# A change to a kernel

A Trainium2 kernel in raw Bass. Each change is traced through the code before it is run; then its result is given, and at the end why.

## The inputs

From the reference program:

~~~python
kernel_name = 'mk_decoder_preln_d2_seqx_r4_5f9f77'
~~~

The reference program's inputs, by name, type and shape:

~~~text
x: float32 [8, 112, 512]
ctx_2048: float32 [8, 375, 512]
mask_BxS2_ik0: int32 [8, 375]
mask_BxS2_bk0: bool [8, 375]
L0_attn_wq: float32 [512, 512]
L0_attn_bq: float32 [512]
L0_attn_wk: float32 [512, 512]
L0_attn_bk: float32 [512]
L0_attn_wv: float32 [512, 512]
L0_attn_bv: float32 [512]
L0_attn_wo: float32 [512, 512]
L0_attn_bo: float32 [512]
L0_xattn_Wq: float32 [512, 512]
L0_xattn_bq: float32 [512]
L0_xattn_Wk: float32 [512, 512]
L0_xattn_bk: float32 [512]
L0_xattn_Wv: float32 [512, 512]
L0_xattn_bv: float32 [512]
L0_xattn_Wo: float32 [512, 512]
L0_xattn_bo: float32 [512]
L0_xattn_ln_gamma: float32 [512]
L0_xattn_ln_beta: float32 [512]
L0_xattn_residual_scale: float32 []
L0_ffn_ln1_w: float32 [512]
L0_ffn_ln2_w: float32 [512]
L0_ffn_Wq: float32 [512, 4096]
L0_ffn_Wk: float32 [512, 512]
L0_ffn_Wv: float32 [512, 512]
L0_ffn_Wo: float32 [4096, 512]
L0_ffn_Wr: float32 [512, 32]
L0_ffn_expert_bias: float32 [32]
L0_ffn_Wg: float32 [32, 512, 256]
L0_ffn_Wu: float32 [32, 512, 256]
L0_ffn_Wd: float32 [32, 256, 512]
L0_ffn_Wsg: float32 [512, 256]
L0_ffn_Wsu: float32 [512, 256]
L0_ffn_Wsd: float32 [256, 512]
L1_attn_Wq: float32 [512, 512]
L1_attn_Wk: float32 [512, 512]
L1_attn_Wv: float32 [512, 512]
L1_attn_Wo: float32 [512, 512]
L1_attn_learnable_bias: float32 [32, 256]
L1_attn_softmax_offset: float32 [32]
L1_xattn_norm_w: float32 [512]
L1_xattn_wq: float32 [512, 512]
L1_xattn_wk: float32 [512, 512]
L1_xattn_wv: float32 [512, 512]
L1_xattn_wo: float32 [512, 512]
L1_xattn_wg: float32 [512, 512]
L1_ffn_w_gate: float32 [2048, 512]
L1_ffn_w_up: float32 [2048, 512]
L1_ffn_w_down: float32 [512, 2048]
~~~

## The kernel

This version passes the check below. Parts that the changes do not touch are left out, as marked.

~~~python
import math
from collections import namedtuple
from contextlib import ExitStack, contextmanager
import numpy as np
import concourse.bass as bass
from concourse import mybir
F32 = mybir.dt.float32
F32R = mybir.dt.float32r
BF16 = mybir.dt.bfloat16
I32 = mybir.dt.int32
U8 = mybir.dt.uint8
ALU = mybir.AluOpType
# ... lines 13 to 15 left out
B, S, D = 8, 112, 512
KC = D // P
T = B * S
NH = 2
HB = B // NH
HT = T // NH
S2 = 375
CK = 3
CW = S2 // CK
S2P = S2 + 1
NEG = -1.0e30
ROPE_BASE = 10000.0
E_MOE, TOPK, EI = 32, 8, 256
NC = EI // P
NP_ = 3
HP = P // 2
NHALF = B * S * TOPK // HP + E_MOE - 1
NBLK = (NHALF + 1) // 2
# ... lines 34 to 40 stand in the diff
SBUF_TOP = 229344
NT = T // P
ROWS_AT = SBUF_TOP - 4 * NT * D
GATE_AT = ROWS_AT - 4 * NT * D
PAIR = 4 * 2 * D
TROWS = (T // P + 1) * P
HR = D + E_MOE
EW = 2 * KC * EI + NC * D
FFN = 2048
NG = 4
GQ = 8
PW = EW // NP_
CONSTS = {}
_at = 0
for _name, _w in (("ident", P), ("halves", 2), ("causal", S),
# ... lines 56 to 79 left out
def ring_parts(b):
    at, left = b * S % RT, S
    while left:
        now = min(left, RT - at)
        yield slice(at, at + now), slice(S - left, S - left + now)
        at, left = (at + now) % RT, left - now
# ... lines 86 to 96 left out
class Early:
# ... lines 98 to 103 left out
    def load(self, sp, loaded):
        for src, raw in zip(self.srcs, self.raws):
            sp.dma_start(raw, src).then_inc(loaded, 16)
    def split_high(self, act, loaded, hi_done):
        act.wait_ge(loaded, 16 * len(self.raws))
        for raw, hi in zip(self.raws, self.his):
            act.activation(hi, raw, ACT.Copy).then_inc(hi_done, 1)
# ... lines 111 to 117 left out
class Norm:
    def __init__(self, nc, g, name, src, kind, eps2=0.0, w=None, keep=None, rows=None, ready=0, loads=(),
# ... lines 120 to 123 left out
        sem = self.stack.enter_context(semaphores(nc, name))
# ... lines 125 to 129 left out
        self.ahead, self.first = (), None
        (self.stats_done, self.aggr_done, self.var_done, self.rstd_done, self.h_done, self.ssq_done, self.ms_done,
         self.rrms_done, self.y_done, self.tr_done, self.hi_done, self.lo_done, self.early_in, self.early_hi,
         self.early_lo) = map(sem, ("stats", "aggr", "var", "rstd", "h", "ssq", "ms", "rrms", "y", "tr", "hi", "lo",
                                    "early_in", "early_hi", "early_lo"))
    def begin(self, ctx, early, ahead=(), first=None):
        ctx.enter_context(self.stack)
        self.early, self.ahead, self.first = early, ahead, first
# ... lines 138 to 176 left out
    def lead_high(self, act, b, bank):
        act.wait_ge(self.tr_done, b + 1)
        act.activation(self.lead_parts[0][:, :, tile(b)], bank[:, :].rearrange("p (k s) -> p k s", k=KC),
                       ACT.Copy).then_inc(self.hi_done, 1)
# ... lines 181 to 184 left out
    def sync(self, sp):
# ... lines 186 to 190 left out
        for dst, src, arrived in self.ahead:
# ... lines 192 to 241 left out
    def scalar(self, act):
        g = self.g
        def transposed_high(b):
            act.wait_ge(self.tr_done, b + 1)
            act.activation(g.hT_hi[:, :, tile(b)], g.bank[b][:, :].rearrange("p (k s) -> p k s", k=KC),
                           ACT.Copy).then_inc(self.hi_done, 1)
        if self.arrived:
            pieces = len(self.early.raws)
            act.wait_ge(self.arrived, 16 * pieces)
            for b in range(NT):
                if b < pieces:
                    act.activation(self.early.his[b], self.early.raws[b], ACT.Copy).then_inc(self.early_hi, 1)
# ... lines 254 to 274 left out
def project(nc, g, norm, name, w_dram, M, out, weights, bias=None, scale=None, rope=None, value=None, also=None,
            early=None, meanwhile=None, parts=None, spill=None, needs=None,
            halve=None, attend=None):
    with ExitStack() as ctx:
        def sb(n, shape, dt=F32):
            return ctx.enter_context(nc.sbuf_tensor(f"{name}_{n}", shape, dt))
        sem = ctx.enter_context(semaphores(nc, name))
        raw, w_hi, w_lo = weights
        if also:
            also_dram, also_raw, also_all_hi, also_all_lo, also_arrived = also
            AW = also_all_hi.shape[1] // (M // 2)
            also_in, also_hi, also_lo, also_seen = map(sem, ("also_in", "also_hi", "also_lo", "also_seen"))
        if early:
            early_in, early_hi, early_lo = map(sem, ("early_in", "early_hi", "early_lo"))
        raw_in = [sem("raw_in0"), sem("raw_in1")]
        hi_done, lo_done, mm_done, out_done = map(sem, ("hi", "lo", "mm", "out"))
        top = ROWS_AT if name == "f_k" else ROWS_AT - PAIR
        if rope:
# ... lines 293 to 295 left out
            swap_done, sin_done, cos_done = map(sem, ("swap", "sin", "cos"))
        if value:
# ... lines 298 to 300 left out
            v_in, v_set, v_hi_done, v_lo_done, v_mm, v_done, part_done = map(
                sem, ("v_in", "v_set", "v_hi", "v_lo", "v_mm", "v_done", "part"))
        assert nc.sbuf_base <= top, (name, nc.sbuf_base, top)
# ... lines 304 to 319 left out
        def _(sp):
# ... lines 321 to 330 left out
            def more_also(i):
                if also and not also_arrived:
                    sp.wait_ge(also_lo, i)
                    sp.dma_start(also_raw[:, :], also_dram[:, bass.ds(i * AW, AW)]).then_inc(also_in, 16)
# ... lines 335 to 346 left out
        def _(act):
            def split_high(i, u):
                act.wait_ge(raw_in[u], 16 * i)
                act.activation(w_hi[:, u, :], raw[:, u, :], ACT.Copy).then_inc(hi_done, 1)
            def also_part(i):
                return also_raw[:, bass.ds(i * AW, AW)] if also_arrived else also_raw[:, :]
            def body(i, last):
                if value and last and not attend:
                    act.wait_ge(v_in, 16)
                    act.activation(v_hi[:, :, :], v_raw[:, :, :], ACT.Copy).then_inc(v_hi_done, 1)
                for u in range(2):
# ... lines 358 to 360 left out
                    for t in range(NH if rope and not near else 0):
# ... lines 362 to 364 left out
                        act.activation(turned[0:64, r, :], g.bank[r][64:P, 0:HT], ACT.Copy).then_inc(swap_done, 1)
                        act.activation(turned[64:P, r, :], g.bank[r][0:64, 0:HT], ACT.Copy).then_inc(swap_done, 1)
                for k in value_chunks(i):
                    act.wait_ge(v_in, 16)
                    act.activation(v_hi[:, k, :], v_raw[:, k, :], ACT.Copy).then_inc(v_hi_done, 1)
                if also:
# ... lines 371 to 374 left out
                    act.activation(also_all_hi[:, bass.ds(i * AW, AW)], also_part(i), ACT.Copy).then_inc(also_hi, 1)
# ... lines 376 to 383 left out
            if parts:
                act.wait_ge(spill[2], 16)
                for b in range(B):
                    act.wait_ge(v_mm, b + 1)
                    act.activation(parts[0](b), g.bank[4 + b % 4][0:S, :], ACT.Copy).then_inc(part_done, 1)
            if halve:
                q_half, scales = halve
                act.wait_ge(out_done, 4 + KC * NH)
                for h in range(2):
                    act.activation(q_half[:, h], out[:, 0:KC, 0:S], ACT.Copy, scale=scales[:, h:h + 1]
# ... lines 394 to 399 left out
        def _(pool):
# ... lines 401 to 412 left out
            def body(i, last):
# ... lines 414 to 427 left out
                if also:
                    pool.wait_ge(also_hi, i + 1)
                    pool.sem_inc(also_seen, 1)
                    raw_part = also_raw[:, bass.ds(i * AW, AW)] if also_arrived else also_raw[:, :]
                    pool.tensor_tensor(also_all_lo[:, bass.ds(i * AW, AW)], raw_part,
                                       also_all_hi[:, bass.ds(i * AW, AW)].bitcast(F32), ALU.subtract).then_inc(also_lo, 1)
# ... lines 434 to 483 left out
        def _(pe):
# ... lines 485 to 508 left out
            if value and not attend:
                pe.wait_ge(v_lo_done, 1)
                rows, count = (P, NT) if heads is None else (S, B)
                for b in range(count):
                    if b >= 4:
                        pe.wait_ge(v_done, b - 3)
                    now = slice(b * rows, (b + 1) * rows)
                    for k in range(KC):
                        x = mm3(pe, g.bank[4 + b % 4][0:rows, :], g.hT_hi[:, k, now],
                                g.hT_lo[:, k, now], v_hi[:, k, :], v_lo[:, k, :], k == 0, k == KC - 1)
# ... lines 519 to 523 left out
def self_attention(nc, g, block, sem, v_lo_done, out_done, all_out, halves_done, name, low, x, qT, kT, v, v_parts, heads, scale,
# ... lines 525 to 551 left out
    (wo_in, q_done, s_done, sr_done, top_done, sub_done, exp_done, t_done, pT_done, pv_done, few_done, rT_mm,
     r_done, oT_done, y_done, add_done, bo_done, sink_set) = map(sem, (
# ... lines 554 to 557 left out
    assert at[0] <= ROWS_AT - PAIR, (name, at[0])
# ... lines 559 to 601 left out
    def _(act):
        def take_q(b):
            if b >= 2:
                act.wait_ge(s_done, SG * (b - 1))
            for i in range(2):
                act.activation(q_half[b % 2][:, i], qT[:, :, b * S:(b + 1) * S], ACT.Copy,
# ... lines 608 to 611 left out
        def turned(n, j):
# ... lines 613 to 615 left out
            act.activation(pT[:, j], ps_t[j % 2][0:NK, 0:4 * S].rearrange("p (h s) -> p h s", h=4), ACT.Copy
                           ).then_inc(pT_done, 1)
        def inverses(b):
# ... lines 619 to 621 left out
            act.activation(r_T[:, :, :], ps_y[:, 0:KC * S].rearrange("p (c s) -> p c s", c=KC), ACT.Copy
# ... lines 623 to 720 left out
    def _(pe):
        def scores(n):
            b = n // SG
            now = slice(b * S, (b + 1) * S)
# ... lines 725 to 732 left out
            for r, (c, i) in enumerate(rounds(n)):
                for j in range(4):
                    q = qT[head_rows(j), c, now] if SG == 1 else q_half[b % 2][head_rows(j), i, c, :]
                    s = pe.matmul(ps_s[j][0:S, r * S:(r + 1) * S], q, kT[head_rows(j), c, now], start=True, stop=True)
# ... lines 737 to 778 left out
        def project_v(b):
            now = slice(b * S, (b + 1) * S)
            for k in range(KC):
                y = mm3(pe, v_bank(b)[0:S, :], g.hT_hi[:, k, now], g.hT_lo[:, k, now], v_parts[0][:, k, :],
# ... lines 783 to 816 left out
def cross_attention(nc, g, name, x, qT, ctx_dram, context, w_hi, w_lo, wo_dram, kind, k_bias=None, v_bias=None,
# ... lines 818 to 821 left out
    with ExitStack() as ctx:
        def sb(n, shape, dt=F32):
            return ctx.enter_context(nc.sbuf_tensor(f"{name}_{n}", shape, dt))
        sem = ctx.enter_context(semaphores(nc, name))
# ... lines 826 to 834 left out
        (wo_in, c_in, c_hi_done, c_lo_done, kv_mm, kv_done, s_done, exp_done, pv_done, r_done, oT_done, y_done, rows_done,
         add_done) = map(sem, (
             "wo_in", "c_in", "c_hi", "c_lo", "kv_mm", "kv", "s", "exp", "pv", "r", "oT", "y", "rows", "add"))
        if clip:
            s_clip = sb("s_clip", [CW, 4, CK, S])
            p_sum = sb("p_sum", [CW, 2, 4, S])
            part_sum, p_sum_done, ones_done = map(sem, ("part_sum", "p_sum", "ones"))
# ... lines 842 to 846 left out
            clip_done, beta_done, st_done, mv_done, var_done, rstd_done, sc_done = map(
                sem, ("clip", "beta", "st", "mv", "var", "rstd", "sc"))
        else:
# ... lines 850 to 855 left out
            one_set, top_done, t_done, pT_done, rd_done, wide_done, rT_mm = map(
                sem, ("one", "top", "t", "pT", "rd", "wide", "rT_mm"))
        ps_s, ps_kv, ps_o, ps_y = g.bank[0:4], g.bank[4:6], g.bank[6], g.bank[7]
        assert nc.sbuf_base <= (ROWS_AT if clip else GATE_AT - 4 * EW), (name, nc.sbuf_base, ROWS_AT if clip else GATE_AT - 4 * EW)
# ... lines 860 to 918 left out
        def _(act):
            def split_high(b):
# ... lines 921 to 923 left out
                act.activation(c_hi[b % 2][:, :, :], c_raw[:, :, :], ACT.Copy).then_inc(c_hi_done, 1)
# ... lines 925 to 1289 left out
def group_attention(nc, g, name, x2, q, kT, v_parts, weights, wq_dram, wo_dram, rope, causal, refill):
# ... lines 1291 to 1297 left out
    with ExitStack() as ctx:
        def sb(n, shape, dt=F32):
            return ctx.enter_context(nc.sbuf_tensor(f"{name}_{n}", shape, dt))
        sem = ctx.enter_context(semaphores(nc, name))
# ... lines 1302 to 1316 left out
        (wh_done, wl_done, qm_done, swap_done, sin_done, cos_done, q_done) = map(sem, (
            "wh", "wl", "qm", "swap", "sin", "cos", "q"))
        (wo_in, wo_free, woh_done, wol_done) = map(sem, ("wo_in", "wo_free", "woh", "wol"))
        (s_done, sr_done, top_done, sub_done, exp_done, den_done, r_done, pn_done, t_done, ph_done, pT_done, pv_done, oh_done, ol_done,
         y_done, add_done) = map(sem, (
# ... lines 1322 to 1433 left out
        def _(act):
            def split_high(i):
# ... lines 1436 to 1439 left out
                act.activation(w_hi[:, i % 2, :], raw[:, i % 2, :], ACT.Copy).then_inc(wh_done, 1)
            def swap(i):
# ... lines 1442 to 1446 left out
                act.activation(turned[0:64, i % 2, :], ps_q[i % 2][64:P, 0:HT], ACT.Copy).then_inc(swap_done, 1)
                act.activation(turned[64:P, i % 2, :], ps_q[i % 2][0:64, 0:HT], ACT.Copy).then_inc(swap_done, 1)
            def output_weights(grp, half):
                for p in (2 * half, 2 * half + 1):
# ... lines 1451 to 1455 left out
                    act.activation(wo_hi[:, piece(p)], wo_raw[:, piece(p % 2)], ACT.Copy).then_inc(woh_done, 1)
# ... lines 1457 to 1459 left out
            def turned_rows(n, u):
# ... lines 1461 to 1463 left out
                act.activation(pT_hi[:, u], heads(score_bank(n, u)[0:S]), ACT.Copy).then_inc(ph_done, 1)
            def heads_high(n, u):
# ... lines 1466 to 1469 left out
                for k, to, at in parts_of(b):
                    o = act.activation(oT_hi[:, (NT * grp + k) % 2, 4 * u:4 * u + 4, to], heads(ps_o[u])[:, :, at], ACT.Copy)
# ... lines 1472 to 1494 left out
        def _(dve):
# ... lines 1496 to 1504 left out
            def put_q(i):
# ... lines 1506 to 1508 left out
                now = q[:, m, t * HT:(t + 1) * HT]
                dve.wait_ge(sin_done, i + 1)
                dve.wait_ge(cos_done, i + 1)
                dve.tensor_tensor(now, now, turned[:, i % 2, :], ALU.add).then_inc(q_done, 1)
# ... lines 1513 to 1587 left out
        def _(pe):
            def query(i):
# ... lines 1590 to 1595 left out
                for k in range(KC):
                    at = slice(k * P, (k + 1) * P)
                    now = slice(t * HT, (t + 1) * HT)
                    o = mm3(pe, ps_q[i % 2][:, 0:HT], w_hi[:, i % 2, at], w_lo[:, i % 2, at],
                            g.hT_hi[:, k, now], g.hT_lo[:, k, now], k == 0, k == KC - 1)
                o.then_inc(qm_done, 1)
            def scores(n):
                grp, b = divmod(n, B)
                now = slice(b * S, (b + 1) * S)
                pe.wait_ge(q_done, UG * grp + (GQ if b < HB else UG))
                for u in range(2):
# ... lines 1607 to 1610 left out
                    for j in range(4):
                        s = pe.matmul(score_bank(n, u)[0:S, j * S:(j + 1) * S], q[:, 4 * u + j, now], kT[:, grp, now],
# ... lines 1613 to 1649 left out
            for n in range(N):
# ... lines 1651 to 1662 left out
                for now in tiles_now:
                    out_rows(*now)
# ... lines 1665 to 1671 left out
def moe(nc, g, name, x, x_back, x2, w, wr_dram, bias, consts_dram, w_dram, rows_dram, sums_dram):
    with ExitStack() as ctx:
        def sb(n, shape, dt=F32):
            return ctx.enter_context(nc.sbuf_tensor(f"{name}_{n}", shape, dt))
        sem = ctx.enter_context(semaphores(nc, name))
# ... lines 1677 to 1688 left out
        assert NMCONST + KC * E_MOE + NT * TOPK >= HR
        assert 4 * (T + 5 * NT * E_MOE + 32) >= 4 * (2 * KC * P + 2 * D)
        bT = nc.alloc_sbuf_tensor_at(f"{name}_bT", [P, 2, KC, P], F32, offset=front_at)
        yb = nc.alloc_sbuf_tensor_at(f"{name}_yb", [P, 2, D], F32, offset=front_at + 4 * 2 * KC * P)
        y = sb("y", [P, NT, D])
        hT = sb("hT", [P, KC, T])
        shared = sb("shared", [P, EW])
        ring = sb("ring", [P, (RING + 1) * EW])
# ... lines 1697 to 1702 left out
        before = sb("before", [P, P], BF16)
# ... lines 1704 to 1711 left out
        row = sb("row", [P, NT, TOPK])
        ended = sb("ended", [E_MOE, 1])
        past = sb("past", [E_MOE, NHC], BF16)
        etab = sb("etab", [1, NHC], I32)
        used = sb("used", [E_MOE, 1])
        used16 = sb("used16", [E_MOE, 2], BF16)
        rank = sb("rank", [E_MOE, 1])
        ranked = sb("ranked", [E_MOE, E_MOE], BF16)
        id16 = sb("id16", [E_MOE, 2], BF16)
        ended16 = sb("ended16", [E_MOE, 2], BF16)
        rtab = sb("rtab", [1, NHC], I32)
        order = sb("order", [1, E_MOE], I32)
        ends = sb("ends", [1, E_MOE], I32)
        to_slot = sb("to_slot", [1, E_MOE])
        slots_at = sb("slots_at", [1, E_MOE], I32)
# ... lines 1727 to 1732 stand in the diff
        idx = sb("idx", [P, NBC], I32)
        upper_idx = sb("upper_idx", [HP, NBC], I32)
        rows = [sb(f"slot_rows{i}", [P, HR]) for i in range(NR - 1)]
        rows.append(nc.alloc_sbuf_tensor_at(f"{name}_slot_rows{NR - 1}", [P, HR], F32, offset=after_scores))
        zero = rows[2][:, :]
        silu = sb("silu", [P, 2, EI])
        prod = sb("prod", [P, 2, EI])
        aT = sb("aT", [P, 2, NC, P])
        ps_n, ps_r = g.bank[0:4], g.bank[4:6]
        ps_gu, ps_a, ps_d, ps_t = g.bank[0:2], g.bank[2], g.bank[3:5], g.bank[5:7]
        ps_c, ps_l = g.bank[5], g.bank[7]
        ps_pos = ps_c[:, 0:NT * E_MOE].rearrange("p (b e) -> p b e", b=NT)
        ps_cnt = ps_c[0:E_MOE, 256:258]
        ps_start = ps_c[:, 260:260 + 2 * E_MOE]
        ps_end = ps_c[0:E_MOE, 328:330]
# ... lines 1748 to 1754 left out
        def mconst(n):
            return mc[:, MCONSTS[n][0]:MCONSTS[n][0] + MCONSTS[n][1]]
        LOADS = (NT + 1) // 2
        (consts_in, wr_in, shared_in, ring_in, rows_set, tail_set, share_set, sums_set) = map(sem, (
            "consts_in", "wr_in", "shared_in", "ring_in", "rows_set", "tail_set", "share_set", "sums_set"))
        early_in = [sem(f"early_in{h}") for h in range(LOADS)]
        late_in = [sem(f"late_in{h}") for h in range(LOADS)]
        rows_in = [sem(f"rows_in{i}") for i in range(NR)]
        summed = [sem(f"summed{i}") for i in range(4)]
        odd_in, odd_first, odd_done = map(sem, ("odd_in", "odd_first", "odd"))
        (zero_set, c16_done, aggr_done, sq_done, ms_done, rrms_done, y_done, tr_done, hT_done, x_done) = map(sem, (
            "zero", "c16", "aggr", "sq", "ms", "rrms", "y", "tr", "hT", "x"))
        (sc_done, scT_done, sct_done, sig_done, step, pos_done, nb_step, start_done, key_step, etab_done,
         or_done, list_done, idx_done) = map(sem, (
             "sc", "scT", "sct", "sig", "step", "pos", "nb_step", "start", "key_step", "etab", "or",
# ... lines 1770 to 1776 stand in the diff
        STEP_MASK = 2 * NT + 2
        STEP_SHARE = 2 * NT + 6
        def sums_of(n):
            return n % 2 if n < NBLK - TAIL else 0
        def pairs_in(at, n):
            return sum(sums_of(m) == at for m in range(n))
        def load_even(e, i, into, arrived):
            e.wait_ge(summed[i], 16 * pairs_in(0, NBLK))
            for h in range(LOADS):
                to = min(2 * h + 2, NT)
                e.dma_start(into[:, 2 * h:to, :],
                            sums_dram[i][2 * h * P:to * P, :].rearrange("(b s) d -> s b d", s=P)
                            ).then_inc(arrived[h], 16)
        def unit_of(b):
            return b if b < FRONT else NBLK + b
        def added_by(u):
            return min(u + 1, FRONT) + max(u - FRONT - NBLK + 1, 0)
        @block.sync
        def _(sp):
# ... lines 1796 to 1809 left out
            for r in range(E_MOE):
                if r >= RING:
                    last = sp.value_load(ends[0:1, r - RING:r - RING + 1], min_val=0, max_val=NBLK)
                expert = sp.value_load(order[0:1, r:r + 1], min_val=0, max_val=E_MOE - 1)
                at = sp.value_load(slots_at[0:1, r:r + 1], min_val=0, max_val=RING * EW)
                if r:
                    sp.wait_ge(ring_in, 16 * r)
                if r >= RING:
                    sp.wait_ge(dn_done, last + FRONT)
                sp.dma_start(ring[:, bass.ds(at, EW)], w_dram[bass.ds(expert, 1)].squeeze(0)).then_inc(ring_in, 16)
            sp.wait_ge(ring_in, 16 * E_MOE)
# ... lines 1821 to 1823 left out
        def _(pool):
            def gather(n):
                if n >= NR:
                    pool.wait_ge(prod_done, FRONT + n - NR + 1)
                    pool.wait_ge(bt_done, n - NR + 1)
                pool.indirect_dma_start(rows[n % NR][:, :], None, rows_dram[:, :],
                                        bass.IndirectOffsetOnAxis(ap=idx[:, n:n + 1], axis=0)
                                        ).then_inc(rows_in[n % NR], 16)
            def scatter(n):
                pool.wait_ge(yb_done, n + 1)
                at = sums_of(n)
                for i, places in ((2 * at, idx[0:HP, n:n + 1]), (2 * at + 1, upper_idx[:, n:n + 1])):
                    if pairs_in(at, n):
                        pool.wait_ge(summed[i], 16 * pairs_in(at, n))
                    pool.indirect_dma_start(sums_dram[i][:, :], bass.IndirectOffsetOnAxis(ap=places, axis=0),
                                            yb[halves[i % 2], n % 2, :], None, compute_op=ALU.add).then_inc(summed[i], 16)
            pool.memset(zero, 0.0).then_inc(zero_set, 1)
            pool.wait_ge(ms_done, 1)
            pool.tensor_tensor(rrms[:, :], ms[:, :], g.const("power"), ALU.pow).then_inc(rrms_done, 1)
            pool.wait_ge(y_done, NT)
            pool.wait_ge(x_back, 16)
            for b in range(NT):
                pool.tensor_tensor(x[:, b, :], x[:, b, :], x2[:, b, :], ALU.add).then_inc(x_done, 1)
            pool.wait_ge(idx_done, 3)
            pool.wait_ge(rows_set, 16 * NT)
# ... lines 1849 to 1861 stand in the diff
            def silu_of(u):
                act.wait_ge(gu_done, u + 1)
                act.activation(silu[:, u % 2, :], ps_gu[u % 2][:, 0:EI], ACT.Silu).then_inc(silu_done, 1)
            def collect_a(u):
                act.wait_ge(at_done, u + 1)
                if u >= 2:
                    act.wait_ge(dn_done, u - 1)
                act.activation(aT[:, u % 2, :, :], ps_a[:, u % 2 * EI:(u % 2 + 1) * EI].rearrange("p (c s) -> p c s", c=NC),
                               ACT.Copy).then_inc(aT_done, 1)
            def collect_rows(n):
                act.wait_ge(bt_done, n + 1)
                if n >= 2:
                    act.wait_ge(gu_done, FRONT + n - 1)
                act.activation(bT[:, n % 2], ps_t[n % 2][:, :].rearrange("p (k s) -> p k s", k=KC),
                               ACT.Copy).then_inc(bT_done, 1)
            for b in range(NT):
                act.wait_ge(tr_done, b + 1)
                act.activation(hT[:, :, tile(b)], ps_n[b % 4][:, :].rearrange("p (k s) -> p k s", k=KC), ACT.Copy).then_inc(hT_done, 1)
            for t in range(NH):
                act.wait_ge(sc_done, t + 1)
                act.activation(scT[:, t * HT:(t + 1) * HT], ps_r[t][0:E_MOE, 0:HT], ACT.Copy).then_inc(scT_done, 1)
# ... lines 1883 to 1885 left out
            def weigh_blocks(b):
                act.wait_ge(ob_done, b + 1)
                act.activation(one_blk[:, b % 4], one_blk[:, b % 4].bitcast(F32), ACT.Copy,
                               scale=mconst("token")[:, b:b + 1]).then_inc(or_done, 1)
            silu_of(0)
            silu_of(1)
            collect_a(0)
            silu_of(2)
            collect_a(1)
            silu_of(3)
            collect_a(2)
            weigh_blocks(0)
            weigh_blocks(1)
            silu_of(4)
            for b in range(2, NT):
                weigh_blocks(b)
            def upper_slot(n):
                rank = act.value_load(rtab[0:1, 2 * n + 1:2 * n + 2], min_val=0, max_val=E_MOE - 1)
# ... lines 1904 to 1920 stand in the diff
                    act.wait_ge(summed[i], 16 * pairs_in(1, NBLK))
                    act.dma_start(into[:, :, :], sums_dram[i][0:T, :].rearrange("(b s) d -> s b d", b=NT)).then_inc(odd_in, 16)
# ... lines 1923 to 1946 stand in the diff
            collect_a(unit_of(FRONT))
            silu_of(unit_of(FRONT + 1))
            act.wait_ge(odd_done, NT)
            load_even(act, 1, x2, late_in)
            collect_a(unit_of(FRONT + 1))
        @block.vector
        def _(dve):
            def prod_shared(b):
                u = unit_of(b)
                dve.wait_ge(silu_done, u + 1)
                if u >= 2:
                    dve.wait_ge(at_done, u - 1)
                dve.tensor_tensor(prod[:, u % 2, :], ps_gu[u % 2][:, EI:2 * EI], silu[:, u % 2, :],
                                  ALU.mult).then_inc(prod_done, 1)
            def add_shared(b):
                u = unit_of(b)
                dve.wait_ge(dn_done, u + 1)
                dve.wait_ge(x_done, b + 1)
                if b >= FRONT:
# ... lines 1966 to 2006 left out
            def places():
# ... lines 2008 to 2037 left out
                dve.tensor_scalar(to_slot[:, :], ps_used[0:1, :], float(EW), None, ALU.mult).then_inc(tab_step, 1)
# ... lines 2039 to 2044 left out
                dve.tensor_scalar(slots_at[:, :], to_slot[:, :], float(RING * EW), None, ALU.add).then_inc(tabs_done, 1)
# ... lines 2046 to 2068 left out
            dve.tensor_copy(before[:, :], mconst("before")).then_inc(c16_done, 1)
# ... lines 2070 to 2088 left out
            add_shared(4)
            def prod_block(n):
                u = FRONT + n
                expert = [dve.value_load(etab[0:1, 2 * n + i:2 * n + i + 1], min_val=0, max_val=E_MOE - 1) for i in range(2)]
                dve.wait_ge(silu_done, u + 1)
                dve.wait_ge(at_done, u - 1)
                for i, now in enumerate(halves):
                    p = dve.scalar_tensor_tensor(prod[now, u % 2, :], ps_gu[u % 2][now, EI:2 * EI],
                                                 rows[n % NR][now, bass.ds(expert[i] + D, 1)], silu[now, u % 2, :],
                                                 ALU.mult, ALU.mult)
                p.then_inc(prod_done, 1)
            def collect_y(n):
                dve.wait_ge(dn_done, FRONT + n + 1)
                if n >= 2:
                    at = sums_of(n - 2)
# ... lines 2104 to 2115 stand in the diff
                if b < FRONT:
                    dve.wait_ge(add_done, b + 1)
# ... lines 2118 to 2130 stand in the diff
                dve.wait_ge(early_in[b // 2], 16)
                dve.tensor_tensor(x[:, b, :], x[:, b, :], y[:, b, :], ALU.add).then_inc(first_sum, 1)
            def add_last(b):
                dve.wait_ge(late_in[b // 2], 16)
                dve.wait_ge(first_sum, b + 1)
# ... lines 2136 to 2141 stand in the diff
            add_shared(5)
            for b in range(6):
                add_first(b)
            add_shared(6)
            add_first(6)
            for b in range(NT):
                add_last(b)
        @block.tensor
        def _(pe):
            def gate_up(u, b):
                if u >= 2:
                    pe.wait_ge(prod_done, u - 1)
                for k in range(KC):
                    at = 2 * EI * k
                    o = pe.matmul(ps_gu[u % 2][:, :], hT[:, k, tile(b)], shared[:, at:at + D],
                                  start=(k == 0), stop=(k == KC - 1))
                o.then_inc(gu_done, 1)
# ... lines 2159 to 2165 stand in the diff
                              start=(k == 0), stop=(k == KC - 1))
                    o = pe.matmul(ps_gu[u % 2][HP:P, :], bT[:, n % 2, k, HP:P], upper[:, n % 2, at:at + D],
                                  start=(k == 0), stop=(k == KC - 1))
                o.then_inc(gu_done, 1)
            def turn_a(u):
                pe.wait_ge(prod_done, u + 1)
                if u >= 2:
                    pe.wait_ge(aT_done, u - 1)
                for c in range(NC):
                    t = pe.transpose(ps_a[:, u % 2 * EI + c * P:u % 2 * EI + (c + 1) * P], prod[:, u % 2, tile(c)],
                                     g.const("ident"))
                t.then_inc(at_done, 1)
            def down_waits(u):
                pe.wait_ge(aT_done, u + 1)
                if u >= 2:
                    pe.wait_ge(add_done, added_by(u - 2))
                if u >= FRONT + 2:
                    pe.wait_ge(yb_done, min(u - FRONT - 1, NBLK))
# ... lines 2184 to 2190 stand in the diff
                              start=(c == 0), stop=(c == NC - 1))
                    o = pe.matmul(ps_d[u % 2][HP:P, :], aT[:, u % 2, c, HP:P], upper[:, n % 2, at:at + D],
                                  start=(c == 0), stop=(c == NC - 1))
                o.then_inc(dn_done, 1)
            def shared_up(b):
                gate_up(unit_of(b), b)
            def shared_down(b):
                u = unit_of(b)
                turn_a(u)
                down_waits(u)
                for c in range(NC):
                    at = 2 * KC * EI + c * D
                    o = pe.matmul(ps_d[u % 2][:, :], aT[:, u % 2, c, :], shared[:, at:at + D],
                                  start=(c == 0), stop=(c == NC - 1))
                o.then_inc(dn_done, 1)
# ... lines 2206 to 2259 left out
            shared_up(3)
            shared_down(2)
            lists(0)
            lists(1)
            shared_up(4)
            for b in range(2, NT):
                lists(b)
            shared_down(3)
            shared_down(4)
            def turn_rows(n):
                pe.wait_ge(rows_in[n % NR], 16 * (n // NR + 1))
                if n >= 2:
                    pe.wait_ge(bT_done, n - 1)
                for k in range(KC):
                    t = pe.transpose(ps_t[n % 2][:, k * P:(k + 1) * P], rows[n % NR][:, k * P:(k + 1) * P], g.const("ident"))
# ... lines 2275 to 2300 stand in the diff
                shared_down(b)
def experts(nc, g, norm, name, w_dram, E, x, a_hi, weights, out):
    U = NH * NC
    early_tiles, late_tiles = range(0, HT // P), range(HT // P, NT)
    with ExitStack() as ctx:
        def sb(n, shape, dt=F32):
            return ctx.enter_context(nc.sbuf_tensor(f"{name}_{n}", shape, dt))
        sem = ctx.enter_context(semaphores(nc, name))
        raw, w_hi, w_lo = weights
        silu = sb("silu", [P, NC, HT])
        prod = sb("prod", [P, NC, HT])
        a_lo = sb("a_lo", [P, 2, NC, T], F32R)
        ps_g, ps_u, ps_d = g.bank[0:2], g.bank[2:4], g.bank[4:8]
        (raw_in, hi_done, lo_done, gu_done, silu_done, prod_done, ah_done, al_done, d_done, acc_done,
         stored) = map(sem, ("raw_in", "hi", "lo", "gu", "silu", "prod", "ah", "al", "d", "acc", "stored"))
        block = ctx.enter_context(nc.Block())
        assert nc.sbuf_base <= GATE_AT - 4 * EW
        PR0, AC0, D0 = NC, NT, NT
# ... lines 2319 to 2333 left out
        def _(sp):
            def body(e, slot, first, last):
                if not first:
                    sp.wait_ge(norm.early_lo, NP_)
                    sp.wait_ge(lo_done, NP_ * e)
                    sp.dma_start(raw[:, :], w_dram[bass.ds(e, 1)].squeeze(0)).then_inc(raw_in, 16)
# ... lines 2340 to 2360 left out
        def _(act):
            def split_high(e, slot, i):
                if i == 0:
                    act.wait_ge(raw_in, 16 * e)
                act.activation(w_hi[:, slot, i * PW:(i + 1) * PW], raw[:, i * PW:(i + 1) * PW], ACT.Copy).then_inc(hi_done, 1)
            def body(e, slot, first, last):
                for n in range(U):
                    t, c = divmod(n, NC)
# ... lines 2369 to 2371 left out
                    act.activation(a_hi[:, slot, c, half(t)], prod[:, c, :], ACT.Copy).then_inc(ah_done, 1)
# ... lines 2373 to 2380 left out
        def _(dve):
# ... lines 2382 to 2385 left out
            def unit(e, slot, n):
                t, c = divmod(n, NC)
# ... lines 2388 to 2409 left out
        def _(pe):
            def gate_up(e, slot, n):
                t, c = divmod(n, NC)
                pe.wait_ge(prod_done, U * e + n + 1)
                for ps, base in ((ps_g, 0), (ps_u, KC * EI)):
                    for k in range(KC):
                        at = slice(base + k * EI + c * P, base + k * EI + (c + 1) * P)
# ... lines 2417 to 2425 left out
            def down(e, slot, tiles):
                for k in tiles:
                    pe.wait_ge(acc_done, bank_free(e, k))
                    for c in range(NC):
                        at = slice(2 * KC * EI + c * D, 2 * KC * EI + (c + 1) * D)
                        y = mm3(pe, ps_d[k % 4][:, :], a_hi[:, slot, c, tile(k)], a_lo[:, slot, c, tile(k)],
                                w_hi[:, slot, at], w_lo[:, slot, at], c == 0, c == NC - 1)
                    y.then_inc(d_done, 1)
            def body(e, slot, first, last):
# ... lines 2435 to 2451 left out
                pe.wait_ge(al_done, U * e + NC)
# ... lines 2453 to 2478 left out
def program(nc, a, out):
    with ExitStack() as ctx:
# ... lines 2481 to 2483 left out
        g.bank = [ctx.enter_context(nc.psum_tensor(f"bank{i}", [P, 512], F32)) for i in range(8)]
# ... lines 2485 to 2507 left out
        loaded = nc.alloc_semaphore("loaded")
# ... lines 2509 to 2511 left out
        x_kv_in, x_ctx_in, y_kv_in, y_ctx_in, b_bias_in, y_mask_in = (
            nc.alloc_semaphore(n) for n in ("x_kv_in", "x_ctx_in", "y_kv_in", "y_ctx_in", "b_bias_in", "y_mask_in"))
# ... lines 2514 to 2525 left out
        small_loads = [(pvec[:, :], a["pvec"], pvec_in), (x_mask[:, :], a["x_mask"], loaded), (y_mask[:, :], a["y_mask"], loaded),
                       (rows0[:, :], a["rows"][0:NROW0].partition_broadcast(P), loaded),
                       (rows[:, :], a["rows"][NROW0:NROW].partition_broadcast(P), loaded)]
        def small_parts(dve):
            dve.memset(g.ones[:, :], 1.0).then_inc(ready, 1)
            dve.wait_ge(loaded, 16 * 4)
# ... lines 2532 to 2545 left out
        def expert_weights(st, name, raw):
            return (raw,
                    st.enter_context(nc.sbuf_tensor(f"{name}_w_hi", [P, 2, EW], F32R)),
                    st.enter_context(nc.sbuf_tensor(f"{name}_w_lo", [P, 2, EW], F32R)))
# ... lines 2550 to 2593 left out
        with ExitStack() as st:
# ... lines 2595 to 2598 left out
            assert (nc.sbuf_base + 31) // 32 * 32 == f_raw_at
# ... lines 2600 to 2616 left out
        with ExitStack() as st:
            qk = st.enter_context(nc.sbuf_tensor("b_qk", [P, 2 * KC, T], F32))
            v = st.enter_context(nc.sbuf_tensor("b_v", [S, 2, 2 * D], F32))
            bias = st.enter_context(nc.sbuf_tensor("b_bias", [S, 32, S], F32))
# ... lines 2621 to 2624 left out
            with transposed(nc, g, "b"), value_parts(nc, "b") as v_parts, ExitStack() as w:
# ... lines 2626 to 2631 left out
                norm = Norm(nc, g, "b_norm", x, "ln", rows=norm_rows).begin(
                    w, first_pair(a["b_wqk"], weights),
                          ahead=[(bias[:, :, :], a["b_bias"], b_bias_in),
# ... lines 2635 to 2644 left out
        with ExitStack() as st:
# ... lines 2646 to 2658 left out
            z_raw = nc.alloc_sbuf_tensor_at("z_raw", [P, EW], F32, offset=GATE_AT - 4 * EW)
# ... lines 2660 to 2664 left out
        with ExitStack() as st:
            a_hi = st.enter_context(nc.sbuf_tensor("z_a_hi", [P, 2, NC, T], F32R))
            assert (nc.sbuf_base + 31) // 32 * 32 == z_hT_at
            with transposed(nc, g, "z", z_norm.lead_parts), ExitStack() as w:
                weights = expert_weights(w, "z", z_raw)
                z_norm.begin(w, first_expert(a["z_w"], weights))
                experts(nc, g, z_norm, "z_exp", a["z_w"], FFN // EI, x, a_hi, weights, out)
# ... lines 2672 to 2676 left out
def expert_rows(gate, up, down):
    e = gate.shape[0]
    gu = [w.reshape(e, KC, P, EI).transpose(0, 2, 1, 3).reshape(e, P, KC * EI) for w in (gate, up)]
    return np.concatenate(gu + [down.reshape(e, NC, P, D).transpose(0, 2, 1, 3).reshape(e, P, NC * D)], axis=2)
def routed_rows(gate, up, down):
    e = gate.shape[0]
    gu = np.stack([w.reshape(e, KC, P, EI) for w in (gate, up)], axis=3)
    gu = gu.transpose(0, 2, 1, 3, 4).reshape(e, P, 2 * KC * EI)
    return np.concatenate([gu, down.reshape(e, NC, P, D).transpose(0, 2, 1, 3).reshape(e, P, NC * D)], axis=2)
def packed(i):
# ... lines 2687 to 2747 left out
    o["z_w"] = expert_rows(*(i["L1_ffn_" + n].reshape(FFN // EI, EI, D).transpose(0, 2, 1) for n in ("w_gate", "w_up")),
                           i["L1_ffn_w_down"].T.reshape(FFN // EI, EI, D))
# ... lines 2750 to 2778 left out
~~~

## The check

Each version is built for the chip and then run in the instruction-level simulator with its race detector on. The run must end, and the outputs must be finite and agree with the reference within bounds. A version can fail by a data race, a semaphore race, a deadlock, NaN or inf, wrong values, a read of memory that it has not written, or a refusal by the build. The simulator fills memory that was never written with NaN and refuses most reads of bytes that still belong to an earlier tile.

## Change 1, to the kernel above

~~~diff
--- before.py
+++ after.py
@@ -34,7 +34,7 @@
 NBC = NBLK + NBLK % 2
 NHC = 2 * NBC
 RT = 3 * P
-NR = 4
+NR = 6
 TAIL = 10
 RING = 5
 FRONT = 5
@@ -1727,6 +1727,7 @@
         upper_at = (nc.sbuf_base + 31) // 32 * 32
         one_row = sb("one_row", [P, 4, TOPK, P], F32R)
         one_blk = sb("one_blk", [P, 4, TOPK, NBC], F32R)
+        assert NBLK % 2 == 0
         assert 4 * TOPK * (P + NBC) >= 2 * EW
         upper = nc.alloc_sbuf_tensor_at(f"{name}_upper", [P, 2, EW], F32, offset=upper_at)
         spare = sb("spare", [P, NBC])
@@ -1770,7 +1771,7 @@
              "list", "idx"))
         (gu_done, silu_done, prod_done, at_done, aT_done, dn_done, add_done) = map(sem, (
             "gu", "silu", "prod", "at", "aT", "dn", "add"))
-        (bt_done, bT_done, yb_done, upper_done) = map(sem, ("bt", "bT", "yb", "upper"))
+        (bt_done, bT_done, yb_done, upper_gate, upper_down) = map(sem, ("bt", "bT", "yb", "upper_gate", "upper_down"))
         (tab_step, rank_mm, tab_mm, tabs_done, ob_done, row_done, first_sum, total_sum) = map(sem, (
             "tab_step", "rank_mm", "tab_mm", "tabs", "ob", "row", "first_sum", "total_sum"))
         block = ctx.enter_context(nc.Block())
@@ -1849,13 +1850,16 @@
             pool.wait_ge(tail_set, 16)
             pool.wait_ge(share_set, 16)
             pool.wait_ge(sums_set, 64)
-            for n in range(3):
+            for n in range(4):
                 gather(n)
-            for n in range(NBLK):
-                if n + 3 < NBLK:
-                    gather(n + 3)
+            for n in range(0, NBLK, 2):
+                for ahead in (n + 4, n + 5):
+                    if ahead < NBLK:
+                        gather(ahead)
                 if n:
+                    scatter(n - 2)
                     scatter(n - 1)
+            scatter(NBLK - 2)
             scatter(NBLK - 1)
         @block.scalar
         def _(act):
@@ -1904,17 +1908,17 @@
                 slot = act.snap(rank % RING * EW)
                 act.wait_ge(ring_in, rank * 16 + 16)
                 return slot
-            def copy_upper_gate(n, slot):
+            def copy_upper_gate(n):
                 if n >= 2:
                     act.wait_ge(gu_done, FRONT + n - 1)
                 for i in range(2):
-                    act.activation(upper[:, n % 2, i * KC * EI:(i + 1) * KC * EI], ring[:, bass.ds(slot + i * KC * EI, KC * EI)],
-                                   ACT.Copy).then_inc(upper_done, 1)
-            def copy_upper_down(n, slot):
+                    act.activation(upper[:, n % 2, i * KC * EI:(i + 1) * KC * EI],
+                                   ring[:, bass.ds(slots[n] + i * KC * EI, KC * EI)], ACT.Copy).then_inc(upper_gate, 1)
+            def copy_upper_down(n):
                 if n >= 2:
                     act.wait_ge(dn_done, FRONT + n - 1)
-                act.activation(upper[:, n % 2, 2 * KC * EI:EW], ring[:, bass.ds(slot + 2 * KC * EI, NC * D)],
-                               ACT.Copy).then_inc(upper_done, 1)
+                act.activation(upper[:, n % 2, 2 * KC * EI:EW], ring[:, bass.ds(slots[n] + 2 * KC * EI, NC * D)],
+                               ACT.Copy).then_inc(upper_down, 1)
             def load_odd():
                 act.wait_ge(x_done, NT)
                 for i, into in ((2, y), (3, x2)):
@@ -1923,24 +1927,22 @@
             collect_a(3)
             act.wait_ge(tabs_done, 4)
             act.wait_ge(list_done, NT)
-            slot = upper_slot(0)
-            copy_upper_gate(0, slot)
+            slots = {0: upper_slot(0)}
+            copy_upper_gate(0)
             collect_a(4)
-            copy_upper_down(0, slot)
-            slot = upper_slot(1)
-            copy_upper_gate(1, slot)
+            slots[1] = upper_slot(1)
+            copy_upper_gate(1)
             collect_rows(0)
             collect_rows(1)
-            copy_upper_down(1, slot)
-            for n in range(NBLK):
-                if 1 <= n < NBLK - 1:
-                    slot = upper_slot(n + 1)
-                    copy_upper_gate(n + 1, slot)
-                silu_of(FRONT + n)
-                if 1 <= n < NBLK - 1:
-                    copy_upper_down(n + 1, slot)
-                if n + 2 < NBLK:
-                    collect_rows(n + 2)
+            for n in range(0, NBLK, 2):
+                for now in (n, n + 1):
+                    silu_of(FRONT + now)
+                    if now + 2 < NBLK:
+                        slots[now + 2] = upper_slot(now + 2)
+                        copy_upper_gate(now + 2)
+                        collect_rows(now + 2)
+                copy_upper_down(n)
+                copy_upper_down(n + 1)
                 if n == NBLK - TAIL + 2:
                     load_odd()
             silu_of(unit_of(FRONT))
@@ -2104,12 +2106,11 @@
                     dve.wait_ge(summed[2 * at], 16 * pairs_in(at, n - 1))
                     dve.wait_ge(summed[2 * at + 1], 16 * pairs_in(at, n - 1))
                 dve.tensor_copy(yb[:, n % 2, :], ps_d[(FRONT + n) % 2][:, :]).then_inc(yb_done, 1)
-            def collect_block(n):
+            def collect_pair(n):
                 u = FRONT + n
-                dve.wait_ge(at_done, u + 1)
-                dve.wait_ge(dn_done, u - 1)
-                dve.tensor_copy(aT[:, u % 2], ps_a[:, u % 2 * EI:(u % 2 + 1) * EI].rearrange("p (c s) -> p c s", c=NC)
-                                ).then_inc(aT_done, 1)
+                dve.wait_ge(at_done, u + 2)
+                dve.wait_ge(dn_done, u)
+                dve.tensor_copy(aT[:, :, :, :], ps_a[:, :].rearrange("p (u c s) -> p u c s", u=2, c=NC)).then_inc(aT_done, 2)
             def add_odd(b):
                 dve.wait_ge(odd_in, 32)
                 dve.wait_ge(x_done, NT)
@@ -2118,13 +2119,15 @@
                 dve.tensor_tensor(x[:, b, :], x[:, b, :], y[:, b, :], ALU.add).then_inc(odd_first, 1)
                 dve.wait_ge(odd_first, b + 1)
                 dve.tensor_tensor(x[:, b, :], x[:, b, :], x2[:, b, :], ALU.add).then_inc(odd_done, 1)
-            for n in range(NBLK):
+            for n in range(0, NBLK, 2):
                 prod_block(n)
+                prod_block(n + 1)
                 if n:
+                    collect_y(n - 2)
                     collect_y(n - 1)
-                collect_block(n)
-                if n >= NBLK - 3:
-                    for b in range(3 * (n - NBLK + 3), min(3 * (n - NBLK + 3) + 3, NT)):
+                collect_pair(n)
+                if n >= NBLK - 4:
+                    for b in range(3) if n == NBLK - 4 else range(3, NT):
                         add_odd(b)
             def add_first(b):
                 dve.wait_ge(add_done, b + 1)
@@ -2136,6 +2139,7 @@
                 dve.tensor_tensor(x[:, b, :], x[:, b, :], x2[:, b, :], ALU.add).then_inc(total_sum, 1)
                 dve.wait_ge(total_sum, b + 1)
                 dve.bn_stats(g.stats[:, b, :], x[:, b, :])
+            collect_y(NBLK - 2)
             collect_y(NBLK - 1)
             prod_shared(5)
             prod_shared(6)
@@ -2159,7 +2163,7 @@
             def gate_up_halves(n, slot):
                 u = FRONT + n
                 pe.wait_ge(prod_done, u - 1)
-                pe.wait_ge(upper_done, 3 * n + 2)
+                pe.wait_ge(upper_gate, 2 * n + 2)
                 for k in range(KC):
                     at = 2 * EI * k
                     pe.matmul(ps_gu[u % 2][0:HP, :], bT[:, n % 2, k, 0:HP], ring[:, bass.ds(slot + at, D)],
@@ -2184,7 +2188,7 @@
             def down_halves(n, slot):
                 u = FRONT + n
                 down_waits(u)
-                pe.wait_ge(upper_done, 3 * n + 3)
+                pe.wait_ge(upper_down, n + 1)
                 for c in range(NC):
                     at = 2 * KC * EI + c * D
                     pe.matmul(ps_d[u % 2][0:HP, :], aT[:, u % 2, c, 0:HP], ring[:, bass.ds(slot + at, D)],
@@ -2275,26 +2279,31 @@
                 t.then_inc(bt_done, 1)
             pe.wait_ge(tabs_done, 4)
             pe.wait_ge(etab_done, 1)
-            turn_rows(0)
-            turn_rows(1)
+            for n in range(4):
+                turn_rows(n)
             def slot_of(n):
                 rank = pe.value_load(rtab[0:1, 2 * n:2 * n + 1], min_val=0, max_val=E_MOE - 1)
                 return pe.snap(rank % RING * EW), pe.snap(rank * 16 + 16)
-            slot, loaded = slot_of(0)
-            for n in range(NBLK):
-                pe.wait_ge(ring_in, loaded)
-                pe.wait_ge(bT_done, n + 1)
-                gate_up_halves(n, slot)
-                if n + 1 < NBLK:
-                    slot_next, loaded = slot_of(n + 1)
+            slots = {0: slot_of(0), 1: slot_of(1)}
+            for n in range(0, NBLK, 2):
+                for now in (n, n + 1):
+                    slot, loaded = slots[now]
+                    pe.wait_ge(ring_in, loaded)
+                    pe.wait_ge(bT_done, now + 1)
+                    gate_up_halves(now, slot)
+                    if now + 2 < NBLK:
+                        slots[now + 2] = slot_of(now + 2)
                 if n:
-                    down_halves(n - 1, slot_before)
-                if n + 2 < NBLK:
-                    turn_rows(n + 2)
+                    down_halves(n - 2, slots[n - 2][0])
+                    down_halves(n - 1, slots[n - 1][0])
+                for ahead in (n + 4, n + 5):
+                    if ahead < NBLK:
+                        turn_rows(ahead)
                 turn_a(FRONT + n)
-                slot_before, slot = slot, slot_next
-            down_halves(NBLK - 1, slot_before)
+                turn_a(FRONT + n + 1)
             shared_up(FRONT)
+            down_halves(NBLK - 2, slots[NBLK - 2][0])
+            down_halves(NBLK - 1, slots[NBLK - 1][0])
             for b in range(FRONT, NT):
                 if b + 1 < NT:
                     shared_up(b + 1)
~~~

### Trace

1. Hunks in order.
- `NR` 4 to 6: two more `slot_rows` tiles, two more `rows_in` semaphores, new `n % NR` indices.
- `assert NBLK % 2 == 0` added.
- `upper_done` split into `upper_gate` and `upper_down`.
- Pool: four gathers first, then two gathers and two scatters per trip.
- ACT: `copy_upper_gate` and `copy_upper_down` read `slots[n]`; writes to `upper`.
- ACT loop in pairs; both down copies move into the loop; `load_odd` at `n == NBLK - TAIL + 2`.
- DVE: `collect_pair` copies all of `ps_a` into `aT`, `aT_done` by 2.
- DVE loop in pairs; `add_odd` regrouped; one more trailing `collect_y`.
- PE: waits `upper_gate >= 2n+2` and `upper_down >= n+1`.
- PE: `turn_rows(0..3)` first, loop in pairs, `shared_up(FRONT)` ahead of the last two downs.

2. Constants. B·S·TOPK = 7168, HP = 64, NHALF = 112 + 31 = 143, NBLK = 72, so the assert holds. NT = 7, FRONT = 5, u = 5 + n. `load_odd` fires at n = 64, an even trip. `add_odd` covers 0..2 at n = 68 and 3..6 at n = 70.

3. Space. HR = 544, so each row tile is 2176 bytes and the growth is 4352 bytes per partition. `ring` is 6·3072·4 = 73728 bytes. Several allocations are left out, so the total cannot be formed. `zero = rows[2]` is still an `sb` tile. Three semaphores are added.

4. `turn_rows(2)` and `(3)` at the start. They wait on `bT_done >= 1` and `>= 2`, given by `collect_rows(0)` and `(1)`, which need only `bt_done` 1 and 2. `gather(3)` has n < NR and no wait. No cycle. `ps_t[0]` is rewritten only after `collect_rows(0)` has finished.

5. `gather(n)` for n ≥ 6 waits on `prod_done >= n` and `bt_done >= n-5`. Pool trip 2 issues `gather(6)`, needing `prod_block(0)` (count 6), and `gather(7)`, needing count 7. Both come in DVE trip 0. The PE's `turn_rows(6)` stands in PE trip 2, after `down_halves(0)` and `(1)`, which do not need Pool. `scatter(0)` follows, needing `yb_done >= 1` from DVE trip 2. `collect_y(2)` in DVE trip 4 waits for `scatter(0)`. The chain is acyclic.

6. `upper`, gate part. ACT trip 0: `silu_of(5)` waits on `gu_done >= 6`, then `copy_upper_gate(2)` waits on `gu_done >= 6`, the end of block 0, the last reader of `upper[:, 0]`. `upper_gate` reaches 2n+2 after the copies for block n, which matches the PE wait.

7. `upper`, down part. `copy_upper_down(n)` waits on `dn_done >= n+4`, which is down(n−2), the previous reader of that half. At ACT trip 2 that means down(0), issued in PE trip 2 after gate(2) and gate(3). Those need copies made in ACT trip 0. down(0) needs `upper_down >= 1`, also from ACT trip 0. In trip 4, down(2) needs the copy from ACT trip 2, which is available by then. Closed.

8. `collect_pair(n)`. `at_done >= u+2` covers both `turn_a`. `dn_done >= u` covers down(n−1), the last reader of `aT`. The half index stays `u % 2` on both sides. For n = 0, `dn_done >= 5` implies `collect_a(4)` has finished. `turn_a(u)` waits on `aT_done >= u-1`; at n = 2 that is 6, met by the jump from 5 to 7, and `turn_a(8)` waits on 7. `down_waits(5)` waits on 6, also met at 7. One increment meets each wait. Whether a wait that falls inside a jump of 2 is flagged, the Trainium skill does not say.

9. Tail. `shared_up(5)` has u = 77 and waits on `prod_done >= 76`, block 70, the previous user of `ps_gu[1]`. `dn_done` counts keep their order: downs 70 and 71 give 76 and 77. `prod_shared(5)` follows `collect_y(71)`, and `turn_a(77)` comes after both downs. No cycle.

10. Ring. EW = 3072; slot = rank % 5, with a sixth slot at offset RING·EW that `slots_at` can name. SP loads rank r after `sp.wait_ge(dn_done, last + FRONT)` with `last = ends[r - RING]`. The lines that compute `ends` and `rtab` are left out. The loop needs `last` to cover the last block that reads rank r−5, so with that block numbered m, SP needs `dn_done >= m + 6`, which is down(m).

11. How far ahead ranks are needed before down(m). Before the change, the PE order was gate(n), then down(n−1). down(m) thus needed gate(m+1) and its upper copy, halves up to 2m+3. ACT's `upper_slot(m+2)` came in ACT trip m+1, after `copy_upper_down(m)`. With rank R ending in half 2m or 2m+1, consecutive ranks reach at most R+3, inside a ring of 5.

12. After the change, for even m: down(m) follows gate(m+2) and gate(m+3), which need `ring_in` for halves 2m+4 to 2m+7. `copy_upper_down(m)` likewise stands behind `upper_slot(m+2)` and `upper_slot(m+3)` in ACT trip m. If R ends in half 2m, half 2m+7 is seven halves later. It can carry rank R+5 when five experts begin within those seven halves. For odd m, down(m) needs halves only up to 2m+5, five halves past 2m, so rank R+5 is reached only if each expert holds a single half.

13. Could rank R+5 fall in that window? Then the PE, or ACT for an upper half, waits on `ring_in` for R+5, SP waits for down(m), and down(m) stands behind that wait: a deadlock. Ranks R+1..R+4 must fit in halves 2m+1..2m+6, six halves for four experts, so at least two of them hold 64 tokens or fewer and none holds many. The mean load is 7168/32 = 224 tokens, or 3.5 halves, about four after padding. Under roughly even routing four experts span about 16 halves and the cycle does not form. Under skewed routing, with several light experts adjacent in rank, it does. The tables `used`, `rank` and `order` show that empty experts are handled. The input draw is not printed.

14. Unused trailing blocks. The rank `rtab` gives them is decided in lines left out. The ring WAR for real blocks is closed by the `dn_done` wait, since down(m) follows both upper copies of block m.

15. Registers. `slots` now keeps snapped values alive: the PE holds up to six pairs (n−2 to n+3) and ACT up to four, and the dictionaries keep references to all 72. The old code rebound a few names (on ACT `slot`; on the PE `slot`, `loaded`, `slot_next` and `slot_before`). How `snap` registers are released, the Trainium skill does not say, so no finding rests on it, though it is a build risk.

16. PSUM banks. `ps_a` (bank 2) is read by DVE only after both transposes, and rewritten only after `aT_done` jumps. `prod_block` waits on `silu_done`. `collect_y(n)` reads `ps_d` under `dn_done`, and down(n) waits on `yb_done >= n-1`, given in DVE trip n before `collect_pair(n)`. At the tail, `collect_a(77)` waits on `at_done >= 78`, and the next transpose into bank 2 is `turn_a(78)`, which waits on `aT_done >= 77` only; those lines are unchanged.

17. Weighing. No fault is certain on every input. The static waits close. The possible faults, in order, are a build refusal over space or registers (steps 3, 15), a data-dependent ring deadlock (step 13), and a semaphore flag (step 8). The riskiest new access is the ring read with a deeper lookahead. `sp.wait_ge(dn_done, last + FRONT)` closes its overwrite, and under roughly even routing the cycle does not form. The forecast is a pass, with deadlock the main alternative.

Verdict before the run: it passes the check (chance of passing: 57 in 100).

### Result

The version passed the check. It also gave the right result on a Trainium2 chip.

## Why change 1 passed

A near version failed with a data race:

~~~text
PsumBankConflict: PSUM bank conflict (core 0): DVE READ(bank2) and the earlier PE WRITE(bank2) both use PSUM bank 2, partitions 0-31, and nothing orders them: the earlier instruction is PE instruction #5177 and engine DVE is only synchronized with PE instructions through #5175.
Prior Instruction I-21104 :  PE Matmult out=[dt.float32@bank2_set+128:[[512, 128], [1, 128]]] in=[dt.float32@consts_set:[[697, 128], [1, 128]], dt.float32@m_prod_set+128:[[512, 128], [1, 128]]] start_tensor_calc=True stop_tensor_calc=True is_transpose=True tile_size=(128, 128) tile_position=(0, 0)  update:S[m_at]++1
[cut]
~~~

From that version to this one:

~~~diff
--- before.py
+++ after.py
@@ -2107,10 +2107,9 @@
                     dve.wait_ge(summed[2 * at + 1], 16 * pairs_in(at, n - 1))
                 dve.tensor_copy(yb[:, n % 2, :], ps_d[(FRONT + n) % 2][:, :]).then_inc(yb_done, 1)
-            def collect_block(n):
+            def collect_pair(n):
                 u = FRONT + n
-                dve.wait_ge(at_done, u + 1)
-                dve.wait_ge(dn_done, u - 1)
-                dve.tensor_copy(aT[:, u % 2], ps_a[:, u % 2 * EI:(u % 2 + 1) * EI].rearrange("p (c s) -> p c s", c=NC)
-                                ).then_inc(aT_done, 1)
+                dve.wait_ge(at_done, u + 2)
+                dve.wait_ge(dn_done, u)
+                dve.tensor_copy(aT[:, :, :, :], ps_a[:, :].rearrange("p (u c s) -> p u c s", u=2, c=NC)).then_inc(aT_done, 2)
             def add_odd(b):
                 dve.wait_ge(odd_in, 32)
@@ -2127,6 +2126,5 @@
                     collect_y(n - 2)
                     collect_y(n - 1)
-                collect_block(n)
-                collect_block(n + 1)
+                collect_pair(n)
                 if n >= NBLK - 4:
                     for b in range(3) if n == NBLK - 4 else range(3, NT):
~~~

The weak place is `ps_a`, PSUM bank 2, whose two halves hold units u and u+1. The Trainium skill's page "PSUM — Partial Sum Buffer" states that two engines on one bank and quadrant collide even at disjoint columns.

The original kernel was protected by order. `turn_a(u + 1)` waits on `prod_done >= u + 2`, and DVE issued that `prod_block` after `collect_block(n)`. The paired loop runs `prod_block(n + 1)` ahead of the collect, so that order is gone.

In the near version `collect_block(n)` waits for the transposes only by `dve.wait_ge(at_done, u + 1)` and reads one half while `turn_a(u + 1)` may write the other; that transpose's `aT_done >= u` was met earlier. The message fits: the PE write is at `bank2_set+128` from `m_prod_set+128` and increments `m_at`, the last transpose of an even unit. DVE is synchronized through #5175, two PE instructions short of #5177. The printed message does not name the DVE read; the only printed DVE read of `ps_a` in that version is `collect_block(n)`, the diff replaces nothing else, and the two missing transposes of an even unit make u odd. That version on a chip: not run.

`collect_pair` closes this with `dve.wait_ge(at_done, u + 2)`, which covers both `turn_a`. The next write, `turn_a(u + 2)`, waits on `aT_done >= u + 1`, which is met only when the single copy adds 2.

The trace in hindsight. Steps 8 and 16 decided it: `at_done >= u+2` covers both transposes into bank 2. Step 17 ranked the ring read riskiest; the near run failed at bank 2.

Step 16 is false in "waits on `aT_done >= 77` only": `turn_a(78)` also waits on `prod_done >= 79`, and `down_waits(77)` ahead of it waits on `aT_done >= 78`, which orders it after `collect_a(77)`. The step closed on "unchanged".

The result settles space (3), registers (15) and the jump of 2 (8). Steps 10, 13 and 14 rested on left-out lines for `ends` and `rtab` and a guess at the routing. The ring deadlock did not occur on these inputs.

To carry over. When a loop is regrouped into pairs and two units share halves of one PSUM bank, check that the reader waits for the PE writes to both halves, since an order that used to come from an engine's instruction sequence may have gone with the regrouping.
